# A change to a kernel

A Trainium2 kernel in raw Bass. Each change is traced through the code before it is run; then its result is given, and at the end why.

## The inputs

The reference program's inputs, by name, type and shape:

~~~text
x: float32 [8, 112, 256]
ctx_1024: float32 [8, 375, 256]
mask_1xSxS2_ik0: int32 [1, 112, 375]
mask_BxSxS2_ik1: int32 [8, 112, 375]
g_xattn: float32 [4]
g_ffn: float32 [4]
L0_xattn_qkv_w: float32 [768, 256]
L0_xattn_qkv_b: float32 [768]
L0_xattn_sa_out_w: float32 [256, 256]
L0_xattn_sa_out_b: float32 [256]
L0_xattn_in_proj_w: float32 [768, 256]
L0_xattn_in_proj_b: float32 [768]
L0_xattn_mha_out_w: float32 [256, 256]
L0_xattn_mha_out_b: float32 [256]
L0_xattn_lin1_w: float32 [1024, 256]
L0_xattn_lin1_b: float32 [1024]
L0_xattn_lin2_w: float32 [256, 1024]
L0_xattn_lin2_b: float32 [256]
L0_xattn_ln1_g: float32 [256]
L0_xattn_ln1_b: float32 [256]
L0_xattn_ln2_g: float32 [256]
L0_xattn_ln2_b: float32 [256]
L0_xattn_ln3_g: float32 [256]
L0_xattn_ln3_b: float32 [256]
L0_ffn_W_r: float32 [256, 256]
L0_ffn_W_k: float32 [256, 256]
L0_ffn_W_v: float32 [256, 256]
L0_ffn_mu_r: float32 [256]
L0_ffn_mu_k: float32 [256]
L1_xattn_Wq: float32 [256, 128]
L1_xattn_bq: float32 [128]
L1_xattn_Wk: float32 [256, 128]
L1_xattn_bk: float32 [128]
L1_xattn_Wv: float32 [256, 128]
L1_xattn_bv: float32 [128]
L1_xattn_Wo: float32 [128, 256]
L1_xattn_bo: float32 [256]
L1_ffn_gate_w: float32 [16, 256]
L1_ffn_Wg: float32 [16, 512, 256]
L1_ffn_Wu: float32 [16, 512, 256]
L1_ffn_Wd: float32 [16, 256, 512]
L1_ffn_Ws_g: float32 [512, 256]
L1_ffn_Ws_u: float32 [512, 256]
L1_ffn_Ws_d: float32 [256, 512]
L2_xattn_Wq: float32 [256, 256]
L2_xattn_bq: float32 [256]
L2_xattn_Wk: float32 [256, 256]
L2_xattn_bk: float32 [256]
L2_xattn_Wv: float32 [256, 256]
L2_xattn_bv: float32 [256]
L2_xattn_Wo: float32 [256, 256]
L2_xattn_bo: float32 [256]
L2_ffn_ln1_w: float32 [2, 256]
L2_ffn_ln1_b: float32 [2, 256]
L2_ffn_ln2_w: float32 [2, 256]
L2_ffn_ln2_b: float32 [2, 256]
L2_ffn_wq: float32 [2, 256, 256]
L2_ffn_wk: float32 [2, 256, 256]
L2_ffn_wv: float32 [2, 256, 256]
L2_ffn_wo: float32 [2, 256, 256]
L2_ffn_bq: float32 [2, 256]
L2_ffn_bk: float32 [2, 256]
L2_ffn_bv: float32 [2, 256]
L2_ffn_bo: float32 [2, 256]
L2_ffn_gate_w: float32 [2, 256, 8]
L2_ffn_gate_b: float32 [2, 8]
L2_ffn_e_w1: float32 [2, 8, 256, 1024]
L2_ffn_e_b1: float32 [2, 8, 1024]
L2_ffn_e_w2: float32 [2, 8, 1024, 256]
L2_ffn_e_b2: float32 [2, 8, 256]
L3_xattn_w_q: float32 [256, 1024]
L3_xattn_w_k: float32 [256, 1024]
L3_xattn_w_v: float32 [256, 1024]
L3_xattn_w_o: float32 [1024, 256]
L3_ffn_w_gate: float32 [1024, 256]
L3_ffn_w_up: float32 [1024, 256]
L3_ffn_w_down: float32 [256, 1024]
~~~

## The kernel

This version passes the check below. Parts that the changes do not touch are left out, as marked.

~~~python
from contextlib import ExitStack
import numpy as np
import concourse.bass as bass
from concourse import mybir
F32 = mybir.dt.float32
BF16 = mybir.dt.bfloat16
I32 = mybir.dt.int32
U32 = mybir.dt.uint32
ALU = mybir.AluOpType
ACT = mybir.ActivationFunctionType
AX_X = mybir.AxisListType.X
B, T, C = 8, 112, 256
S2 = 375
P = 128
KC = C // P
LANES = 4
ITERS = B // LANES
TOP2 = 2
PAIRS = B * TOP2
SEQ_ITEMS = LANES * TOP2
# ... lines 21 to 26 left out
E2, FF = 8, 1024
# ... lines 28 to 44 left out
    def at(self, it, r=0, j=0):
        return self.sem, it * (self.times * self.lanes) + (self.base + r * self.lanes + j + 1)
# ... lines 47 to 61 left out
    def __init__(self, tiles, heads, d, keys, key_tiles, wq, wk, wv, bq=None, bk=None, bv=None,
                 mask=None, guard=False, masked=None, by_parity=None, q_rows=None, turned=None):
        self.tiles, self.heads, self.d, self.keys, self.key_tiles = tiles, heads, d, keys, key_tiles
# ... lines 65 to 85 left out
def flamingo(nc, A, out):
    ctx = ExitStack()
    with ctx:
# ... lines 89 to 93 left out
        def phase(turns, one=(), lanes=LANES, **times):
            return phase_signals(known, make, turns, one, lanes, times)
        psum = ctx.enter_context(nc.psum_tensor("psum", [P, 8, 512], F32))
        bank = [psum[:, i, :] for i in range(8)]
        bank_s, bank_t = bank[0:4], bank[4:8]
        bank_bf = [b.bitcast(BF16) for b in bank]
        X = sb("x_state", [T, B, C])
# ... lines 101 to 105 left out
        cols = sb("columns", [P, sum(COLS.values()) ])
# ... lines 107 to 126 left out
        one_col = sb("one_column", [P, 1])
# ... lines 128 to 135 left out
        tok_slot = sb("token_slots", [T, PAIRS], U32)
# ... lines 137 to 147 left out
        LB = 4864
        arena = sb("arena", [P, LANES * LB])
        at = {"n": 0}
# ... lines 151 to 184 left out
        off = {}
# ... lines 186 to 239 left out
        tinies = [tiny, three(arena[0:T, off["w"] + 1024:off["w"] + 1024 + 20 * LANES], 20)]
# ... lines 241 to 244 left out
        gate_rows = [[arena[0:E2, j * LB + at_:j * LB + at_ + T] for j in range(LANES)]
                     for at_ in (off["s"], off["c"] + 520)]
        gate_rows_all = [lanes[0:E2, :, at_:at_ + T] for at_ in (off["s"], off["c"] + 520)]
        acc_pairs = [[lanes[0:T, 2 * h:2 * h + 2, off["w"] + 256 + it * C:off["w"] + 256 + (it + 1) * C]
                      for h in range(2)] for it in range(ITERS)]
        h2w = [three(arena[:, j * LB + off["c"]:j * LB + off["c"] + 2 * KC * T], 2) for j in range(LANES)]
        n = off["c"] + 72
        hrow = [three(arena[0:T, j * LB + n:j * LB + n + 2 * C], 2) for j in range(LANES)]
        n += 2 * C
        picks = arena[0:T, n:n + P].rearrange("t (g e) -> t g e", e=E2)
        picks_of = arena[0:T, n:n + P].rearrange("t (b k e) -> t b k e", k=TOP2, e=E2)
        before = arena[0:T, LB + n:LB + n + T]
        steps = arena[0:1, LB + n + T:LB + n + T + 30]
        groups_before = arena[:, 2 * LB + n:2 * LB + n + P]
        n += 3 * LB
        chunks_before = arena[0:E2, n:n + P]
        chunks_upto, whole = arena[0:E2, n + P:n + P + E2], arena[0:E2, n + P + E2:n + P + E2 + MAX_OF]
        of_expert = arena[:, n + P + 15:n + P + 15 + E2]
        assert n + P + 15 + E2 <= 3 * LB + off["w"]
        count = arena[:, 2048:2048 + T]
        place = arena[0:T, LB + 2048:LB + 2048 + P].rearrange("t (g e) -> t g e", e=E2)
        placef = arena[0:T, 2 * LB + 2048:2 * LB + 2048 + PAIRS]
        fill, used = arena[0:E2, 3 * LB + 2048:3 * LB + 2048 + MAX_OF], arena[0:E2, 3 * LB + 2060:3 * LB + 2061]
        held = arena[0:1, 3 * LB + 2100:3 * LB + 2100 + 240].rearrange("o (c e) -> o c e", e=E2)
# ... lines 269 to 275 stand in the diff
        tok_hid = [arena[:, s * LB + 2048:s * LB + 2048 + 8 * P] for s in range(2)]
        tok_x = [arena[:, (2 + s) * LB + 2048:(2 + s) * LB + 2048 + C] for s in range(2)]
        tok_xT = [three(arena[:, (2 + s) * LB + 2048 + C:(2 + s) * LB + 2048 + 2 * C], 2) for s in range(2)]
        tok_y = [arena[:, (2 + s % 2) * LB + 2048 + (2 + s // 2) * C:(2 + s % 2) * LB + 2048 + (3 + s // 2) * C]
                 for s in range(TOK_SLOTS)]
        tok_got = stream[0:T, 4096:8192].rearrange("t (i j k c) -> t i j k c", i=ITERS, j=LANES, k=TOP2)
# ... lines 282 to 287 left out
        def row(name, n=T):
# ... lines 289 to 291 left out
        NORM_A, NORM_B, NORM_A2, NORM_B2 = range(4)
        def f_norms(l):
            return (0, 2, 4, 5) if l == 0 else (0, 1, 2, 3)
        def norm_counts(n, of_x=1):
            m = n - of_x
            return dict(stats_done=m, var_ready=m, veps_ready=2 * m, rstd_ready=2 * m, normed=n)
# ... lines 298 to 319 left out
        af = [Attention(2, 8, 16, T, 1, w_f[l][0], w_f[l][1], w_f[l][2], f"f{l}_bq", f"f{l}_bk",
# ... lines 321 to 324 left out
        one = ("rstd_ready", "veps_ready")
        use = {k: n * ITERS for n, k in enumerate(("l0x", "l0f", "l1x", "rt", "l2x", "f0", "l3x", "l3f"))}
# ... lines 327 to 335 left out
        two = dict(lanes=2)
        p_ex = phase(E1 // EX_SLOTS, gu_out=1, e_gelu=1, e_hid=1, e_out=1, e_kept=1, lanes=EX_SLOTS)
        p_sh = phase(B // 2, gu_out=1, e_gelu=1, e_hid=1, e_out=1, added=1, **two)
        p_l2x = phase(ITERS, one, **norm_counts(1), turned=1, xT_ready=1, proj_out=1, x_added=1,
# ... lines 340 to 351 left out
        p_m.append(phase(ITERS, lanes=1, gu_out=2 * SEQ_ITEMS, e_gelu=2 * SEQ_ITEMS,
                         e_out=SEQ_ITEMS, added=SEQ_ITEMS))
# ... lines 354 to 377 left out
        s_route, s_rmm, s_tokadd, s_scat, s_zero, s_rconst, s_tid, s_picks, s_wo0 = (make(n) for n in (
# ... lines 379 to 406 left out
        def x_norm(v, k, p, it, dst):
            wait_first(v, s_xrstd, it + (use[k] + 1))
            for j in range(LANES):
                b = it * LANES + j
                v.tensor_scalar(dst(j), x_at(it, j), x_mean[:, bass.ds(b, 1)], x_rstd[:, bass.ds(b, 1)],
                                ALU.subtract, ALU.mult).then_inc(p["normed"].sem, 1)
        def x_stats_ahead(v, k, p, it):
            x_stats(v, it + (use[k] + 1), (ITERS - 1) - it, lambda j: p["x_added"].at(it - 1, 0, j))
        def norm_stats(v, p, it, r, src, ready=None):
# ... lines 416 to 423 left out
        def norm_rstd(g, p, it, r):
            for h in range(2):
                wait_first(g, *p["var_ready"].at(it, r, 2 * h + 1))
                of = slice(2 * h, 2 * h + 2)
                g.tensor_scalar(veps[:, of], mv[:, of, 1], EPS, None, ALU.add).then_inc(p["veps_ready"].sem, 1)
                g.wait_ge(*p["veps_ready"].at(it, 2 * r + h))
                g.tensor_tensor(rstd[:, of], veps[:, of], minus_half[0:T, of], ALU.pow).then_inc(p["rstd_ready"].sem, 1)
        def norm_apply(v, p, it, r, src, dst):
            for j in range(LANES):
                if j % 2 == 0:
                    v.wait_ge(*p["rstd_ready"].at(it, 2 * r + j // 2))
                v.tensor_scalar(dst(j), src(j), mv[:, j, 0:1], rstd[:, j:j + 1], ALU.subtract,
                                ALU.mult).then_inc(p["normed"].sem, 1)
# ... lines 437 to 439 left out
        def turn(pe, p, it, r, rn, src, idle=0, free=None):
            keep_busy(pe, bank_t[3], idle)
            for j in range(LANES):
                if free is not None and free(j) is not None:
                    pe.wait_ge(*free(j))
                pe.wait_ge(*p["normed"].at(it, rn, j))
# ... lines 446 to 449 left out
        def keep_turned(act, p, it, r):
            for j in range(LANES):
                act.wait_ge(*p["turned"].at(it, r, j))
                act.copy(xT[j], three(bank_t[j][:, 0:2 * T], 2)).then_inc(p["xT_ready"].sem, 1)
# ... lines 454 to 480 left out
        def keys_ahead(pe, a, p, it, js, keys_ready, keys_out):
            for j in js:
                pe.wait_ge(*keys_ready(it, j))
# ... lines 484 to 487 left out
        def keep_keys_ahead(act, a, p, it, js, keys_out):
            for j in js:
                act.wait_ge(*keys_out.at(0, j))
                if a.bk is None:
                    last = act.copy(kT[j][:, 0:a.keys], keys_bank(j)[:, 0:a.keys])
                else:
# ... lines 494 to 500 stand in the diff
                    if free is not None:
                        pe.wait_ge(*free(j))
                    pe.wait_ge(*p["xT_ready"].at(it, rx, j))
                    if keys_ready is not None:
                        pe.wait_ge(*keys_ready(it, j))
                else:
                    pe.wait_ge(*p["rowmin_ready"].at(it, m * a.steps - 1, j))
                k = keys_of(j)
                if m or j >= ahead:
                    matmuls(pe, bank_s[j][:, 0:a.keys], [(a.wk[:, c, f], k[:, c, :]) for c in range(KC)])
                matmuls(pe, bank_s[j][:, Q_AT:Q_AT + T], [(a.wq[:, c, f], xT[j][:, c, :]) for c in range(KC)])\
                    .then_inc(p["kq_out"].sem, 1)
            def values_of(m, j):
# ... lines 514 to 516 left out
                k = keys_of(j)
# ... lines 518 to 522 left out
            def scores_of(r):
                m, s = r // a.steps, r % a.steps
                for j in range(LANES):
                    rows = a.rows(s, j)
                    if s == 0:
                        pe.wait_ge(*p["q_ready"].at(it, m, j))
                        if m == 0 and j < ahead:
                            pe.wait_ge(*p["k_ready"].at(it, 0, j))
                    else:
                        pe.wait_ge(*p["rowmin_ready"].at(it, r - 1, j))
                    if a.whole_pairs:
                        lhs, rhs = qT[j][rows, 0, :], split[j][rows, :, :]
# ... lines 535 to 540 stand in the diff
                m, s = r // a.steps, r % a.steps
                if s:
                    pe.wait_ge(*p["probs_T"].at(it, r - 1))
                    pe.wait_ge(*p["probs_rest_T"].at(it, r - 1))
# ... lines 545 to 588 left out
            for m in range(a.tiles):
                for s in range(a.steps):
# ... lines 591 to 609 left out
                    if not more and onto is not None:
                        for j in range(2):
                            pe.wait_ge(*p["rowmin_ready"].at(it, r, j))
                            onto(j)
                    if not more and last_step is not None:
                        pe.wait_ge(*p["rowmin_ready"].at(it, r, LANES - 1))
                        last_step()
# ... lines 617 to 622 left out
                    if not more and onto is not None:
                        for j in range(2, LANES):
                            pe.wait_ge(*p["rowmin_ready"].at(it, r, j))
                            onto(j)
# ... lines 627 to 633 stand in the diff
                    v.wait_ge(*p["kq_out"].at(it, m, j))
                    for e in range(2):
                        v.tensor_scalar(split[j][:, e, :], bank_s[j][:, 0:T], col(a.bk, m), parity[:, e:e + 1],
                                        ALU.add, ALU.mult)
                elif m == 0 and j < ahead:
# ... lines 639 to 641 left out
                if b is None:
# ... lines 643 to 649 left out
            def keep_v(m, j):
# ... lines 651 to 653 left out
                if a.bv is None:
                    last = v.tensor_copy(vd, vs)
                else:
                    bv = a.bv[0:a.key_w, m * P:(m + 1) * P].unsqueeze(1).broadcast_to([a.key_w, a.key_tiles, P])
                    last = v.tensor_tensor(vd, vs, bv, ALU.add)
                last.then_inc(p["v_ready"].sem, 1)
            def mask_and_min(r):
                if r >= 2:
# ... lines 662 to 667 stand in the diff
                            out=a.masked(r, j)[0:T, ks], in0=bank_s[j][0:T, ks], in1=a.mask(j), scale=1.0,
                            scalar=3.0e38, op0=ALU.add, op1=ALU.min, accum_out=rowmin[:, j, n:n + 1])
                    last.then_inc(p["rowmin_ready"].sem, 1)
            def keep_rest(r):
# ... lines 672 to 674 left out
                if a.whole_pairs:
                    if r % a.steps + 1 < a.steps and (between is None or r not in between):
# ... lines 677 to 730 left out
        def attend_scalar(act, a, p, it, ahead=0, own=()):
# ... lines 732 to 762 left out
            def keep_sums(m):
                act.wait_ge(*p["rinv_out"].at(it, m))
                act.copy(inv_all, three(turned_inv[:, 0:LANES * T], LANES)).then_inc(p["rinv_T"].sem, 1)
# ... lines 766 to 787 left out
        def attend_gpsimd(g, a, p, it, between=None):
            for m in range(a.tiles):
                if a.paired:
                    for j in range(LANES):
                        g.wait_ge(*p["v_ready"].at(it, m, j))
                        n = a.key_tiles
                        g.tensor_tensor(a.by_parity[j][0:a.key_w, :, 0:n * P].rearrange("s e (k f) -> s e k f", k=n),
                                        V[j][0:a.key_w, 0:n, :].unsqueeze(1).broadcast_to([a.key_w, 2, n, P]),
                                        parity_row[0:a.key_w, :, :].unsqueeze(2).broadcast_to([a.key_w, 2, n, P]),
                                        ALU.mult).then_inc(p["v_split"].sem, 1)
                if between is not None and m in between:
                    between[m]()
                wait_first(g, *p["rinv_ready"].at(it, 2 * m + 1 if a.guard else m))
                for j in range(LANES):
                    last = g.tensor_copy(three(spread[j], a.heads),
                                         rinv[:, j, 0:a.heads].unsqueeze(2).broadcast_to([T, a.heads, a.d]))
                last.then_inc(p["rinv_spread"].sem, 1)
# ... lines 805 to 811 left out
        def project_out(pe, p, it, r, w, ready, onto=False, stop=True, lanes_of=range(LANES), to=bank_s):
# ... lines 813 to 821 left out
        def add_gated(v, p, it, src, gate, ready):
            for j in range(LANES):
                v.wait_ge(*ready(j))
                v.scalar_tensor_tensor(x_at(it, j), src(j), gates[0:T, gate:gate + 1], x_at(it, j), ALU.mult,
                                       ALU.add).then_inc(p["x_added"].sem, 1)
# ... lines 827 to 872 left out
        def _(sp):
# ... lines 874 to 877 left out
            def context(which, it, j, before=None):
                if before is not None:
                    sp.wait_ge(*before)
# ... lines 881 to 949 left out
            for it in range(ITERS):
                for j in range(LANES):
                    if it:
                        context("l2", it, j, p_l2x["v_out"].at(0, a2.tiles - 1, j))
                        sp.wait_ge(*p_l2x["rowmin_ready"].at(0, a2.tiles * a2.steps - 1, j))
# ... lines 955 to 1008 left out
            for it in range(ITERS):
                for j in range(LANES):
                    sp.wait_ge(*p_l3f["x_added"].at(it, 0, j))
# ... lines 1012 to 1015 left out
        def _(g):
            g.memset(minus_half[:, :], -0.5).then_inc(s_half, 1)
            g.memset(one_col[:, :], 1.0).then_inc(s_half, 1)
# ... lines 1019 to 1032 left out
            for it in range(ITERS):
# ... lines 1034 to 1045 left out
                for j in range(LANES):
                    g.wait_ge(*p["normed"].at(it, 2, j))
# ... lines 1048 to 1051 left out
                norm_rstd(g, p, it, 2)
# ... lines 1053 to 1057 left out
            def rstds_twice(group):
                of, n = slice(group * LANES, (group + 1) * LANES), 4 + 5 * group
                a, b = tiny[:, 15, :], tiny[:, 18, :]
                g.wait_ge(s_xrstd, use["f0"] + group + 1)
                g.tensor_tensor(a, x_rstd[:, of], x_rstd[:, of], ALU.mult).then_inc(s_half, 1)
# ... lines 1063 to 1069 left out
                g.tensor_tensor(tiny[:, 16 + group, :], b, x_rstd[:, of], ALU.mult).then_inc(s_half, 1)
            p = p_l2x
            x_rstds(g, use["l2x"] + 1, 1)
            attend_gpsimd(g, a2, p, 0)
            x_rstds(g, use["l2x"] + 2, 0)
            rstds_twice(0)
            attend_gpsimd(g, a2, p, 1)
# ... lines 1077 to 1094 stand in the diff
            def rows_at(it, r):
                return g.value_load(tok_base[0:1, bass.ds(it * TOK_SLOTS + r, 1)], min_val=0, max_val=SPARE * P)
            def chunk_rows(at_, r):
# ... lines 1098 to 1119 left out
            def gather(i):
                for j in range(LANES):
                    for k in range(TOP2):
                        n = (i * LANES + j) * TOP2 + k
# ... lines 1124 to 1126 left out
            def gather_rest():
                for j in range(LANES):
                    g.wait_ge(s_yg[j], TOP2 * 16)
# ... lines 1130 to 1153 left out
        def _(act):
# ... lines 1155 to 1157 left out
            act.copy(sv_T, three(bank[1], 4)).then_inc(s_folded, 1)
            keep_turned(act, p_l0x, 0, 0)
            act.wait_ge(s_fold, 2)
            act.copy(w_sv, three(bank[2], 2)).then_inc(s_folded, 1)
            act.wait_ge(s_fold, 3)
            act.copy(rows[0:T, 0, :], bank[3][0:T, 0:C]).then_inc(s_folded, 1)
            for it in range(ITERS):
# ... lines 1165 to 1168 left out
                else:
                    act.wait_ge(s_fold, 4)
                    act.copy(norm0[:, :, :], three(bank[5][:, 256:256 + 4 * KC], 4)).then_inc(s_folded, 1)
# ... lines 1172 to 1182 left out
            for it in range(ITERS):
# ... lines 1184 to 1192 left out
                for j in range(LANES):
# ... lines 1194 to 1196 left out
                    act.activation(sig_rows[j], bank_s[j][0:T, 0:C], ACT.Sigmoid).then_inc(p["sig"].sem, 1)
# ... lines 1198 to 1203 left out
            for it in range(ITERS):
                for j in range(LANES):
                    act.wait_ge(*p["turned"].at(it, 0, j))
                    act.copy(rxT[j], three(bank_t[j][:, 0:2 * T], 2)).then_inc(p["xT_ready"].sem, 1)
                for j in range(LANES):
                    b = it * LANES + j
                    act.copy(xnT_all[:, :, b, :], three(bank_t[j][:, 0:2 * T], 2)).then_inc(p["xT_spread"].sem, 1)
# ... lines 1211 to 1215 left out
            act.copy(scoreT, bank[0][:, 0:T]).then_inc(s_ract, 1)
# ... lines 1217 to 1222 left out
            with act.Fori(0, E1 // EX_SLOTS) as i:
                for n in range(EX_SLOTS + 1):
# ... lines 1225 to 1234 left out
                    act.copy(eo[:, i * EX_SLOTS + s, :], bank[s % 2 * 3 + 2][0:T, 0:C]).then_inc(p_ex["e_kept"].sem, 1)
# ... lines 1236 to 1240 left out
            act.copy(normf[:, :, :], three(bank[7][:, 0:8 * KC], 8)).then_inc(s_folded, 1)
# ... lines 1242 to 1244 left out
            for it in range(ITERS):
                if it:
                    keep_keys_ahead(act, a2, p_l2x, it, range(2), keys_l2[0])
                keep_turned(act, p_l2x, it, 0)
                attend_scalar(act, a2, p_l2x, it, ahead=2 if it else 0)
# ... lines 1250 to 1252 left out
            def keep_gate_rows(p, l, it):
                act.wait_ge(*p["cw_turned"].at(it))
                act.copy(gate_rows_all[l], three(bank[6][0:E2, 0:LANES * T], LANES)).then_inc(p["cwT_ready"].sem, 1)
            def keep_accs(p, it):
                for h in range(2):
                    act.wait_ge(*p["b2_out"].at(it, 0, 2 * h + 1))
                    act.copy(acc_pairs[it][h], three(bank[7 - h][0:T, :], 2)).then_inc(p["acc_ready"].sem, 2)
# ... lines 1260 to 1270 left out
            for l in range(2):
                p = p_f[l]
                first2 = f_norms(l)[NORM_A2]
                for it in range(ITERS):
                    keep_turned_affine(act, p, it, 0, normf[:, 4 * l, :], normf[:, 4 * l + 1, :])
# ... lines 1276 to 1284 stand in the diff
                        keep_second(act, p, it, normf[:, 6, :], normf[:, 7, :])
                    for j in range(LANES):
                        wait_first(act, *p["normed"].at(0, first2 + it, j))
                        act.copy(accs[j][:, it, :], bank_s[j][0:T, 0:C]).then_inc(p["acc_kept"].sem, 1)
                gate_exp(p, 1)
                if l == 1:
                    for n in range(ITERS * SEQ_ITEMS):
# ... lines 1292 to 1296 left out
                act.wait_ge(s_rmm, 3)
                act.copy(count, bank[0][:, 0:T]).then_inc(s_route, 1)
# ... lines 1299 to 1345 left out
        def _(pe):
# ... lines 1347 to 1450 left out
            for it in range(ITERS):
                for j in range(LANES):
                    pe.wait_ge(*p["normed"].at(it, 0, j))
# ... lines 1454 to 1457 left out
                for j in range(LANES):
                    if it == 0:
                        pe.wait_ge(*p_l1x["x_added"].at(ITERS - 1, 0, j))
# ... lines 1461 to 1558 left out
            def pair_hidden(n):
# ... lines 1560 to 1563 left out
                for half in range(2):
                    if n >= 2:
                        pe.wait_ge(*p["e_gelu"].at(0, 2 * (n - 2) + half))
                    for m in range(4 * half, 4 * half + 4):
                        last = matmuls(pe, bank[n % 2 * 2 + half][:, m % 4 * T:(m % 4 + 1) * T],
                                       [(w1[:, c, m * P:(m + 1) * P], h2w[r // TOP2][:, it, c * T:(c + 1) * T])
# ... lines 1570 to 1580 left out
            def turn_second(it):
                p = p_f[1]
                keep_busy(pe, bank_t[3], 6)
                for j in range(LANES):
                    pe.wait_ge(*p["normed"].at(0, NORM_A2 + it, j))
# ... lines 1586 to 1588 left out
                last.then_inc(p["hmean_sum"].sem, 1)
                for j in range(LANES):
                    for c in range(KC):
# ... lines 1592 to 1604 stand in the diff
                    pe.wait_ge(s_wf1, 80)
                for it in range(ITERS):
                    turn(pe, p, it, 0, (at_norm[NORM_A + it]) - it * p["normed"].times, first[it], 0 if it else ([0, 32][l]),
                         (lambda j: p["xT_ready"].at(0, 1, 3 if j == 2 else j) if l == 1 and j < 3
# ... lines 1609 to 1623 stand in the diff
                        for j in range(LANES):
                            last = matmuls(pe, bank[7][0:T, 256 + j * E2:256 + (j + 1) * E2],
                                           [(hmean[:, 1, j, c:c + 1].broadcast_to([P, T]), w_f[1][4][:, c, :])
# ... lines 1627 to 1629 left out
                    turn(pe, p, it, 1, (at_norm[NORM_A2 + it]) - it * p["normed"].times, [h[:, it, :] for h in hrow], 6)
# ... lines 1631 to 1635 left out
                if l == 1:
                    items = ITERS * SEQ_ITEMS
# ... lines 1638 to 1646 left out
                    continue
                p = p_m[0]
                pe.wait_ge(s_picks, ITERS * TOP2)
# ... lines 1650 to 1656 stand in the diff
                pe.matmul(bank[3][0:T, E2:2 * E2], used.broadcast_to([E2, T]), ident[0:E2, 0:E2], start=True,
                          stop=True).then_inc(s_rmm, 1)
                for i in range(ITERS):
# ... lines 1660 to 1717 left out
            for it in range(ITERS):
# ... lines 1719 to 1724 left out
                attend_tensor(pe, a3, p, it, 0, lambda j: cT[j], ctx_ready("l3"), ahead=2 if it else 0,
                              last_step=(lambda: turn_quantized(0)) if it else None)
# ... lines 1727 to 1753 left out
            def down_of(it, j):
                if it == 0 or j != 1:
                    pe.wait_ge(*p["x_added"].at(it, 0, j - 1 - (it if j else 0)))
# ... lines 1757 to 1759 left out
            def projection(j):
                if j:
                    pe.wait_ge(*p["h_part"].at(0, 0, UNITS - 2 if j == 1 else UNITS - 3))
                project_out(pe, p_l3x, ITERS - 1, 0, w_o3, lambda n: p_l3x["o_T"].at(ITERS - 1, a3.tiles - 1),
                            lanes_of=(j,), to=proj3_bank)
# ... lines 1765 to 1792 left out
        def _(v):
# ... lines 1794 to 1798 left out
            v.tensor_copy(ident_bf[:, :], ident[:, :]).then_inc(p_x["x_added"].sem, LANES)
# ... lines 1800 to 1815 left out
            for it in range(ITERS):
# ... lines 1817 to 1836 left out
                def sums_of(h):
                    for j in range(2 * h, 2 * h + 2):
                        v.wait_ge(*p["proj_out"].at(it, 2, j))
                        v.wait_ge(*p["residual"].at(it, 1, j))
                        v.tensor_tensor(y[j], bank_s[j][0:T, 0:C], xa[j], ALU.add).then_inc(p["summed"].sem, 1)
# ... lines 1842 to 1846 left out
                def scaled_of(h):
                    for j in range(2 * h, 2 * h + 2):
                        v.wait_ge(*p["var_ready"].at(it, 2, j))
                        v.scalar_tensor_tensor(y[j], y[j], mv[:, j, 0:1], made[:, 0, :], ALU.subtract,
                                               ALU.mult).then_inc(p["normed"].sem, 1)
                def added_of(h):
                    v.wait_ge(*p["rstd_ready"].at(it, 4 + h))
                    for j in range(2 * h, 2 * h + 2):
                        v.wait_ge(*p["normed"].at(it, 4 if it == ITERS - 1 else 3, j))
                        v.wait_ge(*p["x_shifted"].at(it, 0, j))
                        v.scalar_tensor_tensor(x_at(it, j), y[j], rstd[:, j:j + 1], x_at(it, j), ALU.mult,
                                               ALU.add).then_inc(p["x_added"].sem, 1)
# ... lines 1859 to 1873 left out
            def gate_values(it):
                for j in range(LANES):
                    v.wait_ge(*p_l0f["proj_out"].at(it, 0, j))
                    v.wait_ge(*p_l0f["sig"].at(it, 0, j))
                    v.tensor_tensor(xa[j], sig_rows[j], bank_s[j][0:T, 0:C], ALU.mult).then_inc(p_l0f["gated"].sem, 1)
# ... lines 1879 to 1961 left out
            def norm_twice(p, it, dst, lanes_of):
                v.wait_ge(s_half, 4 + 5 * (it + 1))
                for j in lanes_of:
                    b = it * LANES + j
                    v.tensor_scalar(dst[j], X[:, b, :], x_mean[:, b:b + 1], tiny[:, 16 + it, j:j + 1], ALU.subtract,
                                    ALU.mult).then_inc(p["normed"].sem, 1)
# ... lines 1968 to 1983 left out
            def gates_first(p, l, it):
# ... lines 1985 to 2004 left out
                if l == 1:
                    v.tensor_copy(ids[:, it * LANES:(it + 1) * LANES, :], gix[:, :, 0:TOP2]).then_inc(p["ids_ready"].sem, 1)
            def gates_second(p, l, it):
                of = slice(it * LANES, (it + 1) * LANES)
                v.wait_ge(*p["g_topf"].at(it))
                for k in range(TOP2):
                    chosen_k = picks_of[:, of, k, :] if l == 0 else gsm[:, 2 + k, :, :]
                    last = v.tensor_tensor(chosen_k, iota8[:, :].unsqueeze(1).broadcast_to([T, LANES, E2]),
                                           gsm[:, 5, :, k:k + 1].broadcast_to([T, LANES, E2]), ALU.is_equal)
                    if l == 0:
                        last.then_inc(s_picks, 1)
                if l == 1:
                    last.then_inc(p["g_step"].sem, 1)
                v.wait_ge(*p["g_exp"].at(it))
                v.tensor_scalar(tiny[:, 2, :], tiny[:, 1, :], 1.0, None, ALU.add).then_inc(p["g_step"].sem, 1)
                v.wait_ge(*p["g_step"].at(it, l + 0))
                v.reciprocal(tiny[:, 3, :], tiny[:, 2, :]).then_inc(p["g_step"].sem, 1)
                v.wait_ge(*p["g_step"].at(it, l + 1))
                v.tensor_tensor(tiny[:, 4, :], tiny[:, 3, :], tiny[:, 1, :], ALU.mult).then_inc(p["g_step"].sem, 1)
                v.wait_ge(*((s_picks, it * TOP2 + TOP2) if l == 0 else p["g_step"].at(it)))
                v.wait_ge(*p["g_step"].at(it, l + 2))
                for k in range(TOP2):
                    chosen_k = picks_of[:, of, k, :] if l == 0 else gsm[:, 2 + k, :, :]
                    v.tensor_tensor(gsm[:, 2 + k, :, :], chosen_k,
                                    tiny[:, 3 + k, :].unsqueeze(2).broadcast_to([T, LANES, E2]), ALU.mult)\
                        .then_inc(p["g_step"].sem, 1)
                v.wait_ge(*p["g_step"].at(it, l + 4))
                v.tensor_tensor(gsm[:, 4 + 2 * it, :, :], gsm[:, 2, :, :], gsm[:, 3, :, :], ALU.add)\
                    .then_inc(p["g_cw"].sem, 1)
                v.tensor_copy(cw[:, of, :], tiny[:, 3:3 + TOP2, :].rearrange("t k j -> t j k"))\
                    .then_inc(p["cw_spread"].sem, LANES)
            def add_tokens(it, j):
                v.wait_ge(s_yg[j], TOP2 * (it + 1) * 16)
                for k in range(TOP2):
                    if k:
                        v.wait_ge(s_tokadd, it * SEQ_ITEMS + TOP2 * j + 1)
# ... lines 2041 to 2044 left out
            def norm_of_tokens(p, it, add=False):
                for h in range(2):
                    for j in range(2 * h, 2 * h + 2):
                        if add:
                            add_tokens(it, j)
                        v.wait_ge(s_tokadd, it * SEQ_ITEMS + TOP2 * (j + 1))
# ... lines 2051 to 2054 left out
            def norm_once(p, it, lanes_of):
                for j in lanes_of:
                    b = it * LANES + j
                    v.tensor_scalar(accs[j][:, it, :], X[:, b, :], x_mean[:, b:b + 1], x_rstd[:, b:b + 1], ALU.subtract,
                                    ALU.mult).then_inc(p["normed"].sem, 1)
            def summed_out(j):
                return bank_s[j][0:T, 0:C]
            def slots_of(i, src, products, done):
                of, half = slice(i * SEQ_ITEMS, (i + 1) * SEQ_ITEMS), P // 2
                v.wait_ge(s_rmm, products)
                v.tensor_tensor(place[:, of, :], src[0:T, 0:half].rearrange("t (g e) -> t g e", e=E2), picks[:, of, :],
                                ALU.mult).then_inc(s_route, 1)
                v.wait_ge(s_route, done + 1)
# ... lines 2068 to 2078 stand in the diff
                    for c in range(KC):
                        last = v.tensor_scalar(hmean[:, 1, :, c], three(bank[7][:, 0:LANES * KC], LANES)[:, :, c],
                                               normf[:, 6, c:c + 1],
# ... lines 2082 to 2084 left out
            def add_pair(n):
                it, r = n // SEQ_ITEMS, n % SEQ_ITEMS
                j, k = r // TOP2, r % TOP2
# ... lines 2088 to 2093 left out
            def add_l2_ffn(it):
                for j in range(LANES):
                    b = it * LANES + j
                    v.wait_ge(*p_m[1]["added"].at(0, TOP2 * b + 1))
# ... lines 2098 to 2100 left out
            for l in range(2):
                p = p_f[l]
                v.wait_ge(s_rows2, 16 if l == 0 else 32)
                lanes_of = range(LANES)
                if l == 0:
                    norm_once(p, 0, lanes_of)
                    x_stats(v, use["f0"] + 1, 1)
                    attend_vector(v, af[l], p, 0, {1: lambda: norm_twice(p, 1, y, (0, 1)), 2: lambda: norm_twice(p, 1, y, (2, 3)),
                                                   4: lambda: norm_once(p, 1, (0, 1)), 5: lambda: norm_once(p, 1, (2, 3))})
                else:
# ... lines 2111 to 2114 left out
                    norm_apply(v, p, 0, NORM_A, acc(0), lambda j: xn[j])
                    attend_vector(v, af[l], p, 0, {4: lambda: [add_tokens(1, j) for j in (0, 1)],
                                                   5: lambda: [add_tokens(1, j) for j in (2, 3)],
# ... lines 2118 to 2126 stand in the diff
                    v.wait_ge(*p["cw_spread"].at(ITERS - 1, 0, LANES - 1))
                    for it in range(ITERS):
                        v.wait_ge(*p["acc_ready"].at(it, 0, LANES - 1))
                        for r in range(SEQ_ITEMS):
                            add_pair(it * SEQ_ITEMS + r)
# ... lines 2132 to 2137 left out
                slots_of(1, bank[2], 4, 6)
                v.wait_ge(s_rmm, 5)
                v.tensor_scalar(fill, whole, bank[1][0:E2, 0:1], None, ALU.is_lt).then_inc(s_route, 1)
                v.wait_ge(s_route, 10)
                v.tensor_reduce(used, fill, AX_X, ALU.add).then_inc(s_route, 1)
                v.wait_ge(s_rmm, 6)
                n = MAX_TURNS * TOK_SLOTS
                v.tensor_tensor(held[:, 0:n, :], bank[3][0:1, 0:E2].unsqueeze(1).broadcast_to([1, n, E2]),
                                steps[:, 0:n].unsqueeze(2).broadcast_to([1, n, E2]), ALU.is_le).then_inc(s_route, 1)
                v.tensor_scalar(held[:, n:n + 1, 0:MAX_TURNS].rearrange("o c e -> o (c e)"), steps[:, n:n + MAX_TURNS],
                                bank[3][0:1, E2 - 1:E2], None, ALU.is_lt).then_inc(s_route, 1)
                v.tensor_scalar(chunks_left, bank[3][0:1, E2:2 * E2], -1.0, float(MAX_OF), ALU.mult, ALU.add)\
                    .then_inc(s_route, 1)
                v.wait_ge(s_route, 13)
                v.tensor_reduce(idf[:, 0:n], held[:, 0:n, :], AX_X, ALU.add)
                v.tensor_reduce(idf[:, n:n + 1], held[:, n, 0:MAX_TURNS], AX_X, ALU.add).then_inc(s_tid, 1)
                v.wait_ge(s_tid, 1)
                v.tensor_scalar(tok_ids[:, :], idf[:, 0:n + 1], float(E2 - 1), None, ALU.min).then_inc(s_tid, 1)
                v.wait_ge(s_route, 14)
                v.tensor_tensor(held[:, 0:n, :], held[:, 0:n, :], chunks_left.unsqueeze(1).broadcast_to([1, n, E2]),
                                ALU.mult).then_inc(s_route, 1)
                v.wait_ge(s_route, 15)
                v.tensor_reduce(basef[:, 0:n], held[:, 0:n, :], AX_X, ALU.add).then_inc(s_route, 1)
                v.wait_ge(s_route, 16)
                v.tensor_tensor(basef[:, 0:n], basef[:, 0:n], steps[:, 0:n], ALU.add).then_inc(s_route, 1)
                v.wait_ge(s_route, 17)
# ... lines 2164 to 2166 left out
                v.tensor_scalar(past_use, basef[:, 0:n], float(SPARE), None, ALU.is_ge).then_inc(s_route, 1)
                v.wait_ge(s_route, 18)
                v.tensor_tensor(basef[:, 0:n], basef[:, 0:n], past_use, ALU.add).then_inc(s_route, 1)
                v.wait_ge(s_route, 19)
# ... lines 2171 to 2208 left out
            def largest_x(it):
                for j in range(LANES):
                    v.wait_ge(*p_l3f["normed"].at(it, 0, j))
# ... lines 2212 to 2282 left out
            def add_ffn(it, j):
                v.wait_ge(*p_l3f["proj_out"].at(it, 0, j))
                v.scalar_tensor_tensor(x_at(it, j), down_banks[it][j % 2][0:T, 0:C], tinies[it][:, 13, j:j + 1], x_at(it, j), ALU.mult,
                                       ALU.add).then_inc(p_l3f["x_added"].sem, 1)
            v.wait_ge(s_gadd, B)
            for it in range(ITERS):
# ... lines 2289 to 2292 left out
                if it:
                    attend_vector(v, a3, p, it, {4: lambda: normalize_x(0), 6: lambda: largest_x(0), 8: lambda: scale_x(0),
                                                 10: lambda: round_x(0), 12: lambda: quantize_x(0)}, ahead=2,
                                  last_step=lambda: keep_quantized(0))
# ... lines 2297 to 2300 left out
            lanes_of = range(LANES)
            def add_attended(j):
                v.wait_ge(*p_l3x["proj_out"].at(ITERS - 1, 0, j))
                v.scalar_tensor_tensor(x_at(1, j), proj3_bank[j][0:T, 0:C], gates[0:T, 3:4], x_at(1, j), ALU.mult,
                                       ALU.add).then_inc(p_l3x["x_added"].sem, 1)
                wait_first(v, *p_l3x["x_added"].at(ITERS - 1, 0, j))
# ... lines 2307 to 2357 left out
    columns = lambda v: v.reshape(-1, P).T
# ... lines 2359 to 2368 left out
    same = expert[:, None] == expert[None, :]
# ... lines 2370 to 2432 left out
~~~

## The check

Each version is built for the chip and then run in the instruction-level simulator with its race detector on. The run must end, and the outputs must be finite and agree with the reference within bounds. A version can fail by a data race, a semaphore race, a deadlock, NaN or inf, wrong values, a read of memory that it has not written, or a refusal by the build. The simulator fills memory that was never written with NaN and refuses most reads of bytes that still belong to an earlier tile. The race detector takes semaphore waits and drains, with what follows from them, as order. Queue order serves between TensorE's matmuls and transposes, except in the row-tile case below; on another engine it does not order a compute instruction's write after an earlier compute instruction's read, whatever the distance. It also counts as data races, when nothing orders them, two engines on one PSUM bank and 32-partition quadrant, reads included; two matmuls from different row tiles of one tiling mode into one bank and quadrant; and two Pool instructions in which different Q7 cores both read or both write the same 16 partitions, the cores being counted from each operand's start partition. A wait on an engine's compute instruction covers its earlier compute instructions. Most reads of SBUF or PSUM bytes last written under another tensor's name are refused, padding included.

## Change 1, to the kernel above

~~~diff
--- before.py
+++ after.py
@@ -269,7 +269,11 @@
         idf = arena[0:1, 3 * LB + 2400:3 * LB + 2430]
         tok_put = arena[0:1, LB + off["w"] + 1024:LB + off["w"] + 1024 + MAX_TURNS * TOK_SLOTS].bitcast(I32)
         past_use = arena[0:1, LB + off["w"] + 1050:LB + off["w"] + 1050 + MAX_TURNS * TOK_SLOTS]
-        whole_of = arena[0:E2, 3 * LB + 2062:3 * LB + 2063]
+        n = 2 * LB + off["w"] + 1024
+        place_first, placef_first = arena[0:T, n:n + P // 2], arena[0:T, n + P // 2:n + P // 2 + SEQ_ITEMS]
+        n += P // 2 + SEQ_ITEMS
+        count_first, whole_of = arena[0:P // 2, n:n + 1], arena[0:E2, n + 1:n + 2]
+        assert n + 2 <= 3 * LB
         chunks_left = arena[0:1, 3 * LB + 2064:3 * LB + 2064 + E2]
         basef = arena[0:1, 3 * LB + 2432:3 * LB + 2462]
         SPARE = E2 * MAX_OF
@@ -494,7 +498,8 @@
                     last = act.activation(kT[j][:, 0:a.keys], keys_bank(j)[:, 0:a.keys], ACT.Identity,
                                           bias=col(a.bk, 0))
                 last.then_inc(p["k_ready"].sem, 1)
-        def attend_tensor(pe, a, p, it, rx, keys_of, keys_ready, onto=None, free=None, ahead=0, last_step=None):
+        def attend_tensor(pe, a, p, it, rx, keys_of, keys_ready, onto=None, free=None, ahead=0, last_step=None,
+                          beside=None):
             def keys_queries(m, j):
                 f = slice(m * P, (m + 1) * P)
                 if m == 0:
@@ -535,6 +540,8 @@
                     else:
                         lhs = split[j][rows, a.odd(s, 0), :] if a.paired else qT[j][rows, 0, :]
                         rhs = kT[j][rows, 0:a.keys]
+                    if j == 0 and beside is not None and r in beside:
+                        beside[r]()
                     pe.matmul(bank_s[j][0:T, 0:a.group * a.keys], lhs, rhs, start=True, stop=True)\
                         .then_inc(p["scores"].sem, 1)
             def turn_probs(r):
@@ -627,7 +634,7 @@
                     if more:
                         values_of(m + 1, 2)
                         values_of(m + 1, 3)
-        def attend_vector(v, a, p, it, between=None, ahead=0, last_step=None):
+        def attend_vector(v, a, p, it, between=None, ahead=0, last_step=None, beside=None):
             def keep_q(m, j):
                 ps, b = bank_s[j][:, Q_AT:Q_AT + T], None if a.bq is None else col(a.bq, m)
                 if a.whole_pairs:
@@ -662,6 +669,8 @@
                     wait_first(v, *p["probs_turned"].at(it, r - 2))
                 for j in range(LANES):
                     wait_first(v, *p["scores"].at(it, r, j))
+                    if j == 0 and beside is not None and r in beside:
+                        beside[r]()
                     for i in range(a.group):
                         ks, n = slice(i * a.keys, (i + 1) * a.keys), r % 2 * 2 + i
                         last = nc.vector.tensor_tensor_reduce(
@@ -1077,18 +1086,24 @@
             x_rstds(g, use["f0"] + 1, 1)
             rstds_twice(1)
             p = p_f[0]
-            for it in range(ITERS):
-                attend_gpsimd(g, af[0], p, it)
-                norm_rstd(g, p, 0, it)
-            g.wait_ge(s_zero, 16)
-            for i in range(ITERS):
-                g.wait_ge(s_route, 5 if i == 0 else 9)
-                g.wait_ge(*p["normed"].at(0, f_norms(0)[NORM_A2 + i], LANES - 1))
-                for j in range(LANES):
+            def scatter(i, lanes_of):
+                for j in lanes_of:
                     for k in range(TOP2):
                         n = (i * LANES + j) * TOP2 + k
                         g.indirect_dma_start(tok_rows, bass.IndirectOffsetOnAxis(ap=tok_slot[:, n:n + 1], axis=0),
                                              hrow[j][:, i, :], None).then_inc(s_scat, 16)
+            attend_gpsimd(g, af[0], p, 0)
+            norm_rstd(g, p, 0, 0)
+            attend_gpsimd(g, af[0], p, 1)
+            g.wait_ge(s_zero, 16)
+            g.wait_ge(s_route, 5)
+            g.wait_ge(*p["normed"].at(0, f_norms(0)[NORM_A2], LANES - 1))
+            scatter(0, (0, 1))
+            norm_rstd(g, p, 0, 1)
+            scatter(0, (2, 3))
+            g.wait_ge(s_route, 9)
+            g.wait_ge(*p["normed"].at(0, f_norms(0)[NORM_B2], LANES - 1))
+            scatter(1, range(LANES))
             g.wait_ge(s_tid, 4)
             turns = g.value_load(tok_ids[0:1, MAX_TURNS * TOK_SLOTS:MAX_TURNS * TOK_SLOTS + 1], min_val=MIN_TURNS,
                                  max_val=MAX_TURNS)
@@ -1276,9 +1291,6 @@
                     if it:
                         gate_exp(p, it - 1)
                     attend_scalar(act, af[l], p, it, own=(1,) if it else ((1, 2, 4, 5), (4, 5, 6))[l])
-                    if l == 0 and it:
-                        act.wait_ge(s_rmm, 1)
-                        act.copy(count[0:P // 2, :], bank[4][0:P // 2, 0:T]).then_inc(s_route, 1)
                     if l == 0:
                         keep_turned_affine(act, p, it, 1, normf[:, 2, :], normf[:, 3, :])
                     else:
@@ -1592,13 +1604,22 @@
                         last = pe.transpose(turned_second(j, c), xn[j][:, c * P:(c + 1) * P], ident[0:T, 0:T])
                     last.then_inc(p["turned"].sem, 1)
             picked = picks.rearrange("t g e -> t (g e)")
-            def slots_of(i, to):
+            def slots_of(i, to, held):
                 of = slice(i * P // 2, (i + 1) * P // 2)
                 held_by = slice(0, (i + 1) * P // 2)
-                pe.matmul(to[0:T, 0:P // 2], before, picked[:, of], start=True, stop=False)
-                pe.matmul(to[0:T, 0:P // 2], count[held_by, :], groups_before[held_by, of], start=False, stop=False)
-                pe.matmul(to[0:T, 0:P // 2], whole_of.broadcast_to([E2, T]), chunks_before[:, of], start=False,
+                pe.matmul(to, before, picked[:, of], start=True, stop=False)
+                pe.matmul(to, held, groups_before[held_by, of], start=False, stop=False)
+                pe.matmul(to, whole_of.broadcast_to([E2, T]), chunks_before[:, of], start=False,
                           stop=True).then_inc(s_rmm, 1)
+            def count_of_first():
+                pe.wait_ge(s_picks, TOP2)
+                pe.matmul(bank_s[0][0:P // 2, 256:257], picked[:, 0:P // 2], one_col[0:T, 0:1], start=True, stop=True)\
+                    .then_inc(s_rmm, 1)
+            def slots_of_first():
+                pe.wait_ge(s_rconst, 16 * 7)
+                pe.wait_ge(s_route, 2)
+                slots_of(0, bank_s[0][0:T, 256:256 + P // 2], count_first.broadcast_to([P // 2, T]))
+                pe.wait_ge(s_rmm, 2)
             for l in range(2):
                 p, first, at_norm = p_f[l], (xn, y), f_norms(l)
                 if l == 1:
@@ -1609,15 +1630,9 @@
                           else p["g_val"].at(0, 0, j)) if it else None)
                     attend_tensor(pe, af[l], p, it, 0, lambda j: xT[j], None,
                                   lambda j: add_on(pe, j, row2(l, "bo"), more=accs[j][:, it, :]),
-                                  None if it or l else lambda j: p_l2x["x_added"].at(ITERS - 1, 0, j))
+                                  None if it or l else lambda j: p_l2x["x_added"].at(ITERS - 1, 0, j),
+                                  beside={5: count_of_first, 6: slots_of_first} if l == 0 and it else None)
                     project_out(pe, p, it, 0, w_f[l][3], lambda j: p["o_T"].at(it, af[l].tiles - 1), onto=True)
-                    if l == 0 and it:
-                        pe.wait_ge(s_picks, TOP2)
-                        pe.matmul(bank[4][0:P // 2, 0:T], picked[:, 0:P // 2], one_col[0:T, 0:1].broadcast_to([T, T]),
-                                  start=True, stop=True).then_inc(s_rmm, 1)
-                        pe.wait_ge(s_rconst, 16 * 7)
-                        pe.wait_ge(s_route, 2)
-                        slots_of(0, bank[5])
                     if l == 1:
                         turn_second(it)
                         pe.wait_ge(*p["hmean_ready"].at(it))
@@ -1650,7 +1665,7 @@
                 pe.matmul(bank[0][:, 0:T], picked, one_col[0:T, 0:1].broadcast_to([T, T]), start=True,
                           stop=True).then_inc(s_rmm, 1)
                 pe.wait_ge(s_route, 6)
-                slots_of(1, bank[2])
+                slots_of(1, bank[2][0:T, 0:P // 2], count)
                 pe.matmul(bank[1][0:E2, 0:T], of_expert, count, start=True, stop=True).then_inc(s_rmm, 1)
                 pe.wait_ge(s_route, 11)
                 pe.matmul(bank[3][0:T, 0:E2], used.broadcast_to([E2, T]), chunks_upto, start=True, stop=True)
@@ -2068,11 +2083,23 @@
                 v.tensor_reduce(placef[:, of], place[:, of, :], AX_X, ALU.add).then_inc(s_route, 1)
                 v.wait_ge(s_route, done + 2)
                 v.tensor_copy(tok_slot[:, of], placef[:, of]).then_inc(s_route, 1)
+            def keep_count_of_first():
+                v.wait_ge(s_rmm, 1)
+                v.tensor_copy(count_first, bank_s[0][0:P // 2, 256:257]).then_inc(s_route, 1)
+            def pick_slots_of_first():
+                v.wait_ge(s_rmm, 2)
+                v.tensor_tensor(place_first.rearrange("t (g e) -> t g e", e=E2),
+                                bank_s[0][0:T, 256:256 + P // 2].rearrange("t (g e) -> t g e", e=E2),
+                                picks[:, 0:SEQ_ITEMS, :], ALU.mult).then_inc(s_route, 1)
+            def keep_slots_of_first():
+                v.wait_ge(s_route, 3)
+                v.tensor_reduce(placef_first, place_first.rearrange("t (g e) -> t g e", e=E2), AX_X, ALU.add)\
+                    .then_inc(s_route, 1)
+                v.wait_ge(s_route, 4)
+                v.tensor_copy(tok_slot[:, 0:SEQ_ITEMS], placef_first).then_inc(s_route, 1)
             def second_norm(p, l, it, dst):
                 n = it if l == 0 else NORM_A2 + it
                 norm_stats(v, p, 0, n, summed_out, lambda j: p["proj_out"].at(it, 0, j))
-                if l == 0 and it:
-                    slots_of(0, bank[5], 2, 2)
                 norm_apply(v, p, 0, n, summed_out, dst)
                 if l == 1:
                     v.wait_ge(*p["hmean_sum"].at(it))
@@ -2118,9 +2145,12 @@
                                                    6: lambda: norm_of_tokens(p, 1)})
                     norm_apply(v, p, 0, NORM_B, acc(1), lambda j: y[j])
                 second_norm(p, l, 0, (lambda j: hrow[j][:, 0, :]) if l == 0 else (lambda j: xn[j]))
-                attend_vector(v, af[l], p, 1, {1: lambda: gates_second(p, l, 0)})
                 if l == 0:
                     v.memset(whole_of, float(MAX_OF)).then_inc(s_route, 1)
+                    attend_vector(v, af[l], p, 1, {1: lambda: gates_second(p, l, 0)}, last_step=keep_slots_of_first,
+                                  beside={5: keep_count_of_first, 6: pick_slots_of_first})
+                else:
+                    attend_vector(v, af[l], p, 1, {1: lambda: gates_second(p, l, 0)})
                 second_norm(p, l, 1, (lambda j: hrow[j][:, 1, :]) if l == 0 else (lambda j: xn[j]))
                 gates_second(p, l, 1)
                 if l == 1:
~~~

### Trace

1. Hunks in order.
 - Arena names: `place_first` (64 columns), `placef_first` (8), `count_first` (1) and a moved `whole_of` (1) start at `2 * LB + off["w"] + 1024`.
 - `attend_tensor` and `attend_vector` gain `beside`, called at j == 0 of step r.
 - Pool: scatters are split and moved around `norm_rstd(g, p, 0, 1)`.
 - ACT: the wait on `s_rmm` 1 and the copy into `count[0:P // 2]` go.
 - PE: `slots_of` takes `to` and `held`; the count and slot matmuls move from banks 4 and 5 to `bank_s[0]` columns 256:320, at r = 5 and 6.
 - DVE: count copy, pick, reduce and cast become three hooks; `second_norm` loses its `slots_of`; the `whole_of` memset moves ahead of attention 1.

2. `s_route` count. Old: memset 1, ACT copy 2, `slots_of` 3, 4, 5. New: memset 1, `keep_count_of_first` 2, `pick_slots_of_first` 3, reduce 4, cast 5, all on DVE. The sixth is ACT's `act.copy(count, bank[0][:, 0:T])`, behind `s_rmm` 3. PE makes that third increment after `pe.wait_ge(s_picks, ITERS * TOP2)`, and the second pair of picks comes from `gates_second(p, l, 1)`, later on DVE than the cast. A wait on an engine's compute instruction covers its earlier compute instructions, so 6 cannot overtake 5. `slots_of(1, bank[2], 4, 6)` then gives 7, 8, 9, and Pool's waits on 5 and 9 still mean the two casts.

3. `s_rmm`: count 1, first slots 2, full count 3, second slots 4, as before. All increments are PE's, in issue order.

4. Does PE write bank 0 while DVE reads it at r = 5? The hook sits after `pe.wait_ge(*p["rowmin_ready"].at(it, r - 1, j))` with j = 0, so DVE has finished bank 0 for r = 4. The printed `n = r % 2 * 2 + i` and interjections up to r = 6 fit two tiles of four steps, so r = 5 and 6 have s = 1 and 2 and take that branch. PE issues the count matmul and then scores(5, 0). DVE waits for scores(5, 0), then `s_rmm` 1, copies column 256, and reduces; `rowmin_ready` follows both. PE next touches bank 0 at r = 6, after that rowmin. Ordered.

5. At r = 6 PE waits rowmin(5, 0), `s_rconst` 112 and `s_route` 2, then runs three matmuls into 256:320. DVE reads them after scores(6, 0) and `s_rmm` 2, before rowmin(6, 0). PE's next write to bank 0 is behind that rowmin. The bank discipline equals that of the scores themselves.

6. Do the scores at r = 6 destroy the slots through `start=True`? The Trainium skill's PSUM page says the first matmul of a group clears bits over the bank, not data. The scores cover 0:`a.group * a.keys` = 0:224, below 256. The slot group is complete before them, and its three matmuls are consecutive. Any partial sum open in bank 0 from elsewhere would already be cut by the per-step scores, which start a group there each time.

7. Row tiles. The scores at r = 6 contract over `rows`, a strip of 32 at s = 2, so row tile 64. The last slot matmul contracts over E2 = 8 rows at partition 0, row tile 0 of the same 32-row mode, into the same bank and quadrants. Queue order does not serve here. The line `pe.wait_ge(s_rmm, 2)` after `slots_of` makes PE wait for that matmul's completion before scores(6, 0). Closed. At r = 5 the count contracts over 112 rows, a full-height tile, so it is not another row tile of the 32-row mode. Inside the slot group the heights are 112, 64 and 8: three modes. Earlier scores in bank 0 completed before the rowmin wait.

8. Operands. `count_first.broadcast_to([P // 2, T])` is [64, 112], stationary with zero step, the form `whole_of` already uses. It replaces a `count` whose columns were all equal, so the sum is the same. Output [64, 1] from 64 picked columns and `one_col` is 64 counts. All PSUM writes are fp32; DVE takes at most one PSUM input in each new op, with `picks` from SBUF.

9. First writers. `whole_of` is set by the memset (1) and `count_first` by the copy (2); PE's wait on 2 covers both. `place_first` is written before the wait on 3, `placef_first` before 4, `tok_slot` before 5. `picks` 0:8 comes from `gates_second(p, 0, 0)` at DVE step 1; PE waits `s_picks` 2 at step 5.

10. Are the new arena bytes free during attention? The layout lines are left out. Printed neighbours: `acc_pairs` end at w + 768; `tinies[1]` sits at w + 1024 in lane 0 and `tok_put`, `past_use` at w + 1024 and beyond in lane 1. `tinies[1]` belongs to layer 3, where other attentions run. The new names span 74 columns in lane 2 within the assert. No printed access overlaps.

11. Could the earlier waits deadlock? PE at r = 5 needs picks from DVE step 1, which precedes rowmin(4). `g_exp` comes from `gate_exp(p, it - 1)`, before ACT's attention 1. PE at r = 6 needs DVE's copy, which precedes rowmin(5, 0), already awaited. `s_rconst` depends on sync-queue lines left out; the constants share the region beside `hrow` and `picks`, written by then. Nothing printed gates those loads on the end of attention 1.

12. Pool: `attend_gpsimd(g, af[0], p, 1)` is issued in full before the wait on `s_route` 5, so DVE can reach `last_step`. `norm_rstd(g, p, 0, 1)` needs DVE, PE and ACT, and nothing that Pool issues later. The `normed` wait names index 4, the first second-norm, which precedes attention 1 on DVE; the last names index 5, as before. `s_zero` is awaited before any scatter. Lanes (0,1), (2,3), then all four give the same 16 scatters.

13. Removed blocks. ACT's first `count` write goes; its full write and PE's wait on 6 remain. `place[:, 0:8]` is no longer written, and `slots_of(1)` uses 8:16 only. Reassigning `n` in the outer scope affects no printed later use. The parameter `held` shadows a name PE does not otherwise use.

14. Forecast: no printed fault. The riskiest new access is the E2-row matmul into bank 0 ahead of scores in another row tile, closed by `pe.wait_ge(s_rmm, 2)`. Remaining doubt lies in unseen arena layout and constant loading.

Verdict before the run: it passes the check (chance of passing: 80 in 100).

### Result

The version passed the check. It also gave the right result on a Trainium2 chip.

## Why change 1 passed

A near version failed with a data race:

~~~text
PsumBankConflict: PSUM bank conflict (core 0): PE WRITE(psum) and the earlier PE WRITE(psum) both use PSUM bank 0, partitions 0-31, and nothing orders them: the earlier instruction is PE instruction #3382 and engine PE is only synchronized with PE instructions through #3368. PSUM collision: two Tensor Engine matmuls from different row tiles (stationary operands at SBUF partitions 0 and 64, tiling mode 32x128) write the same PSUM bank quadrant (partitions 0-111 and 0-111) without ordering. The PE array runs different row tiles of one tiling mode concurrently; on trn2 this is NRT error 1004 (PSUM_COLLISION) at 4 or more fp32 columns per matmul and silently wrong sums at 1-2 columns.
[cut]
~~~

From that version to this one:

~~~diff
--- before.py
+++ after.py
@@ -1620,4 +1620,5 @@
                 pe.wait_ge(s_route, 2)
                 slots_of(0, bank_s[0][0:T, 256:256 + P // 2], count_first.broadcast_to([P // 2, T]))
+                pe.wait_ge(s_rmm, 2)
             for l in range(2):
                 p, first, at_norm = p_f[l], (xn, y), f_norms(l)
@@ -2147,5 +2148,5 @@
                 if l == 0:
                     v.memset(whole_of, float(MAX_OF)).then_inc(s_route, 1)
-                    attend_vector(v, af[l], p, 1, {1: lambda: gates_second(p, l, 0), 5: keep_slots_of_first},
+                    attend_vector(v, af[l], p, 1, {1: lambda: gates_second(p, l, 0)}, last_step=keep_slots_of_first,
                                   beside={5: keep_count_of_first, 6: pick_slots_of_first})
                 else:
~~~

The change puts the first slot matmuls into bank 0 in front of the scores of step 6. The last of them has `whole_of.broadcast_to([E2, T])` as stationary operand: 8 rows at partition 0, so a 32-row tile. The scores of step 6 take `qT[j][rows, 0, :]`, a strip at partition 64 by the message, in the same 32-row mode, and write the same bank and quadrants. Different columns do not help.

The rule is in the check, in the PSUM page of the Trainium skill and in the message: TensorE queue order does not order two matmuls from different row tiles of one mode in one bank and quadrant. `pe.wait_ge(s_rmm, 2)` at the end of `slots_of_first` closes it, because the second `s_rmm` increment hangs on that very matmul.

The near version lacks the line. Its message names bank 0, partitions 0-111 twice, stationary partitions 0 and 64 and mode 32x128; the earlier instruction #3382 is likely the `whole_of` matmul and the later one the scores of lane 0. That version also ran `keep_slots_of_first` in `between` at 5; the message does not concern it, and that placement with the wait present is not run.

The old code wrote the slots to `bank[5]` after the projection, away from these scores.

The trace in hindsight. The forecast was right. Step 7 decided it: it found row tiles 0 and 64, the shared 32-row mode and bank 0, and named `pe.wait_ge(s_rmm, 2)`, as the near run confirms. The recount agrees: 74 new columns, `s_route` 1 to 5 on DVE, 6 on ACT, 7 to 9 for the second slots, 16 scatters, and `normed` indices 4 and 5.

Step 6's 224 columns, step 10's free bytes, step 11's constant loads and the place of `last_step` in step 12 rested on lines left out. The pass settles the doubts about arena overlap, deadlock and `s_rconst` for this check, and the chip run gave the right result.

To carry over. carried over: when a small-contraction matmul moves into a PSUM bank that row-strip matmuls also write, compare the start partition of the stationary operands and the tiling mode of each pair in one bank and quadrant, not only of neighbours; where they are different row tiles of one mode, look for a wait that proves the earlier matmul complete, or an explicit drain.
